# A change to a kernel

A Trainium2 kernel in Tile. Each change is traced through the code before it is run; then its result is given, and at the end why.

## The inputs

From the reference program:

~~~python
kernel_name = 'mk_adaln_ffn_d2_seqx_r4_59dd1c'
~~~

The reference program's inputs, by name, type and shape:

~~~text
x: float32 [8, 256, 512]
itok_Bx257_0_4111: int32 [8, 257]
itok_B_37_3939: int32 [8]
itok_B_0_6: int32 [8]
L0_cond_Wq: float32 [512, 512]
L0_cond_Wk: float32 [256, 512]
L0_cond_Wv: float32 [256, 512]
L0_cond_Wo: float32 [512, 512]
L0_cond_q_norm_scale: float32 [64]
L0_cond_k_norm_scale: float32 [64]
L0_cond_k_blocks: float32 [4112, 4, 16, 64]
L0_cond_v_blocks: float32 [4112, 4, 16, 64]
L0_ffn_gate_w: float32 [8, 512]
L0_ffn_W: float32 [512, 512]
L0_ffn_atoms: float32 [64, 4096]
L0_ffn_expert_atom_weights: float32 [8, 64]
L0_ffn_importance: float32 [8, 4096]
L0_ffn_mask_idx: int32 [4096]
L1_cond_W: float32 [512, 512]
L1_cond_A: float32 [8, 16, 512]
L1_cond_Bm: float32 [8, 512, 16]
L1_cond_scalings: float32 [8]
L1_ffn_gate_w: float32 [512, 8]
L1_ffn_fc1_w: float32 [8, 512, 512]
L1_ffn_fc1_b: float32 [8, 512]
L1_ffn_fc2_w: float32 [8, 512, 512]
L1_ffn_fc2_b: float32 [8, 512]
L1_ffn_alpha: float32 [8]
~~~

## The kernel

This version passes the check below. Parts that the changes do not touch are left out, as marked.

~~~python
from contextlib import ExitStack
import concourse.bass as bass
import concourse.tile as tile
from concourse import mybir
from concourse.masks import make_identity
from concourse._compat import with_exitstack
F32 = mybir.dt.float32
I32 = mybir.dt.int32
F32R = mybir.dt.float32r
BF16 = mybir.dt.bfloat16
AF = mybir.ActivationFunctionType
ALU = mybir.AluOpType
# ... lines 13 to 16 left out
B, T, D = 8, 256, 512
N = B * T
NT = N // P
NTB = N // 512
KC = D // P
# ... lines 22 to 28 left out
NS = 4096
NSC = NS // P
ATOMS = 64
# ... lines 32 to 49 left out
def two_layer_kernel(ctx: ExitStack, tc: tile.TileContext, io: dict, out: list):
# ... lines 51 to 135 left out
    def dispatch(oh, ps, tag, fill=lambda n: None, hot=None, meanwhile=lambda: None):
# ... lines 137 to 166 left out
        nc.vector.tensor_scalar(ends[0][:, 4:], size, MAGIC * P, None, ALU.subtract)
        base = route.tile([P, E], F32, name="base")
        nc.vector.tensor_tensor(base, pr[:, 0, :], ends[0][:, 4:], ALU.subtract)
# ... lines 170 to 177 left out
        slot = route.tile([P, NT, E], F32, name="slot")
# ... lines 179 to 189 left out
        first = route.tile([P, 2 * NT], F32, name="first")
        nc.vector.tensor_scalar(
            first, pos, P / 2 - 0.5, MAGIC * P, ALU.subtract, ALU.add
        )
        nc.vector.tensor_scalar(first, first, MAGIC * P, None, ALU.subtract)
        first_b = route.tile([P, 2 * NT], BF16, name="first_b")
        nc.vector.tensor_copy(first_b, first)
        q = route.tile([P, 2 * NT], BF16, name="q")
        nc.vector.tensor_tensor(q, pos, first, ALU.subtract)
# ... lines 199 to 206 left out
        for k in range(CUT):
            ks = slice(k * step, (k + 1) * step)
# ... lines 209 to 274 left out
    def split(dst, src, lo_eng=None):
        hi, lo = dst
        nc.scalar.copy(hi, src)
        (lo_eng or nc.vector).tensor_tensor(lo, src, hi, ALU.subtract)
# ... lines 279 to 284 left out
    def half_tile(pool, tag="big", name="half"):
        return pool.tile([P, 2, KC, D], F32R, name=name, tag=tag)
    def gate_weights(wg, raw, gate_name, pool, ps, tag):
        gw = pool.tile([P, KC, E], F32, name="gw")
        nc.sync.dma_start(gw, io[gate_name].rearrange("(c p) e -> p c e", p=P))
        nc.gpsimd.memset(wg.bitcast(F32), 0.0)
        pw = ps.tile([P, KC, E], F32, name="pw", tag=tag)
        for m in range(KC):
            for k in range(KC):
                nc.tensor.matmul(
                    pw[:, m, :],
                    raw[:, k, m * P : (m + 1) * P],
# ... lines 297 to 301 left out
    def sum_logits(lg, g, tb, ps, tag):
# ... lines 303 to 307 left out
        nc.vector.tensor_reduce(
            lg[:, 4 * tb : 4 * tb + 4, :],
# ... lines 310 to 313 left out
    big = ctx.enter_context(tc.tile_pool(name="big", bufs=10))
    keep = ctx.enter_context(tc.tile_pool(name="keep", bufs=2))
    def big_tile(name, dtype=F32):
        return big.tile([P, 8 * D], dtype, name=name, tag="big")
    with ExitStack() as att:
# ... lines 319 to 327 left out
        nc.sync.dma_start(kv_i, io["kv_lens"].partition_broadcast(P))
        kvf = ap.tile([P, B], F32, name="kvf")
        slot_i = ap.tile([P, B], I32, name="slot_i")
        xsrc = io["xT"].rearrange("(c p) n -> p c n", p=P)
# ... lines 332 to 337 left out
        def slot(n):
            nonlocal now
            now = n
            for _, f in sorted(slot_work.pop(n, []), key=lambda work: work[0]):
                f()
        def split_later(dst, src):
            hi, lo = dst
            later(1, lambda: nc.scalar.copy(hi, src))
            later(2, lambda: nc.vector.tensor_tensor(lo, src, hi, ALU.subtract), 3)
        with ExitStack() as proj:
# ... lines 348 to 354 left out
            pst = proj.enter_context(tc.tile_pool(name="pst", bufs=2, space=PSUM))
            wq = [big.tile([P, KC, 1024], F32R, name=f"wq{a}", tag="big") for a in range(2)]
            wsrc = io["wqkvT"].rearrange("(c p) o -> p c o", p=P)
# ... lines 358 to 360 left out
            nc.sync.dma_start(inv, io["inv_freq"].partition_broadcast(P))
# ... lines 362 to 367 left out
            for n, src in enumerate(("q_scale", "k_scale")):
                nc.sync.dma_start(gain[:, n, :], io[src].partition_broadcast(P))
            wo_raw = stage[1][:, KC:]
            nc.sync.dma_start(wo_raw, io["wo"].rearrange("(c p) o -> p c o", p=P))
            zero = dp.tile([P, 2, E], F32, name="zero")
            nc.vector.memset(zero[:, 0, :], 0.0)
            nc.scalar.copy(zero[:, 1, :], zero[:, 0, :])
# ... lines 375 to 392 left out
            early = big.tile([P, 8, 512], F32, name="early", tag="big")
            w0 = early[:, KC:]
            trig = [P, NT, HALF]
            ang, turn, wrap = (
                early[:, n].rearrange("p (i d) -> p i d", d=HALF) for n in range(3)
            )
            def reduce_angles():
# ... lines 400 to 406 left out
                nc.vector.tensor_scalar(turn, turn, MAGIC, None, ALU.subtract)
                for c in (C1, C2):
                    nc.vector.scalar_tensor_tensor(ang, turn, -c, ang, ALU.mult, ALU.add)
            def cosine_angles():
# ... lines 411 to 414 left out
                both = early[:, :2].rearrange("p n f -> p (n f)")
                nc.vector.tensor_scalar(both, both, PI_CLAMP, -PI_CLAMP, ALU.min, ALU.max)
                nc.vector.tensor_scalar(gain, gain, 1.0, None, ALU.add)
            def sines():
                both = early[:, :2].rearrange("p n f -> p (n f)")
                nc.scalar.activation(aux[:, :2].rearrange("p n f -> p (n f)"), both, AF.Sin)
                nc.sync.dma_start(w0, io["w0T"].rearrange("(c p) o -> p c o", p=P))
            reduce_angles()
            C.update(constants(wp))
            for k in range(KC):
# ... lines 425 to 427 left out
                for n, raw in enumerate((stage[0][:, KC + k, :], stage[1][:, k, :])):
                    ns = slice(n * 512, (n + 1) * 512)
                    split((wq[0][:, k, ns], wq[1][:, k, ns]), raw)
            cosine_angles()
            gain4 = gain.rearrange("p n (v d) -> p (n v) d", v=2)
            def rotation(tb):
                full = [P, 4, 4, HALF]
                for n in range(2):
                    nc.vector.tensor_tensor(
                        turned_gain[:, n].rearrange("p i n (v d) -> p i (n v) d", v=2),
                        gain4[:, None, :, :].to_broadcast(full),
                        trigs[:, 1 - n, 4 * tb : 4 * tb + 4, None, :].to_broadcast(full),
# ... lines 440 to 442 left out
            def load_tables():
                for b in range(B):
                    v = nc.sync.value_load(slot_i[0:1, b : b + 1], min_val=0, max_val=NBLK)
                    nc.sync.dma_start(
                        tab_i[:, b, :],
                        io["table"][b : b + 1, bass.ds(v, NW)]
# ... lines 449 to 462 left out
            def tables():
# ... lines 464 to 503 left out
                    c0 = c * P // BLOCK
                    nc.vector.tensor_tensor(
                        mine[:, :, c, :], dth, tab[:, :, c0 : c0 + ND], ALU.mult
                    )
                yield
                nc.vector.tensor_reduce(krow, mine, AX.X, ALU.add)
                nc.vector.scalar_tensor_tensor(
                    krow,
                    krow,
                    float(BLOCK),
                    off[:, :, None].to_broadcast([P, B, NCK]),
                    ALU.mult,
                    ALU.add,
                )
                yield
                cand16 = idxp.tile([P, B, NCAND], F32, name="cand16")
                nc.vector.tensor_scalar(
                    cand16, tab[:, :, WIN // BLOCK :], float(BLOCK), None, ALU.mult
                )
                nc.vector.tensor_copy(cfirst, cand16)
                yield
                nc.vector.tensor_tensor(cfirst[:, :, 0], cfirst[:, :, 0], low, ALU.add)
                nc.vector.tensor_scalar(clast, cand16, float(BLOCK - 1), None, ALU.add)
                nc.vector.scalar_tensor_tensor(
                    clast[:, :, NCAND - 1],
                    low,
                    -1.0,
                    cand16[:, :, NCAND - 1],
                    ALU.add,
                    ALU.add,
                )
                yield
                nc.vector.tensor_copy(shift, j_i)
                nc.vector.scalar_tensor_tensor(
                    shift, shift, FAR, cand16, ALU.add, ALU.subtract
                )
                yield
                nc.vector.tensor_tensor(
                    shift, shift, low[:, :, None].to_broadcast([P, B, NCAND]), ALU.subtract
                )
                yield
            def find_rows(b, room, part):
                if part == 0:
                    found[b] = room() if callable(room) else room
                m = found[b]
                if part < NCK:
                    row = krow[:, b, part : part + 1]
                    nc.vector.scalar_tensor_tensor(
                        m[:, part, :], clast_r, row, shift_r, ALU.is_ge, ALU.mult
                    )
                    nc.vector.scalar_tensor_tensor(
                        m[:, part, :], cfirst_r, row, m[:, part, :], ALU.is_le, ALU.mult
                    )
                    return
                w = win[:, b, :]
                nc.vector.tensor_reduce(w, m, AX.X, ALU.max)
                has = ap.tile([P, 2, NCK], F32, name="has", bufs=2)
                nc.vector.tensor_scalar(has[:, 0, :], w, 0.5, SKIP, ALU.is_gt, ALU.mult)
                nc.vector.tensor_scalar(has[:, 1, :], w, 0.5, SKIP, ALU.is_lt, ALU.mult)
                nc.vector.tensor_tensor(w, w, krow[:, b, :], ALU.add)
                nc.vector.tensor_tensor(has[:, 0, :], has[:, 0, :], krow[:, b, :], ALU.add)
                nc.vector.tensor_scalar(w, w, -FAR, 0.0, ALU.add, ALU.max)
                nc.vector.tensor_scalar(idx_old[:, b, :], has[:, 0, :], 0.0, None, ALU.max)
                nc.vector.tensor_tensor(idx_new[:, b, :], w, has[:, 1, :], ALU.add)
            def gather(b, chunks, new):
                if b not in kv_of:
                    kv_of[b] = big_tile("kv")
                for c in chunks:
                    rows_c = kv_of[b][:, c * KV : (c + 1) * KV]
                    if new:
                        gathered(rows_c, kv_new, idx_new[:, b, c : c + 1], N - 1)
                    else:
                        gathered(
                            rows_c, io["cache"], idx_old[:, b, c : c + 1], NPOOL * BLOCK - 1
                        )
            flat = delta_d[: D * D, :].rearrange("(c p r) e -> c p r e", p=P, r=D)
            w0e = []
            def delta_base(i):
                k, r = i // 4, (i % 4) * P
                if i == 0:
# ... lines 584 to 590 stand in the diff
                if i % 4 == 3:
                    nc.sync.dma_start(flat[k], w0e[k])
            eaw = dp.tile([E, 2, ATOMS], F32, name="eaw")
            imp = dp.tile([P, NSC, E], F32, name="imp")
            mix = dp.tile([P, 2, E], F32R, name="mix")
            atoms = {}
            weighted = dp.tile([P, NSC, E], F32, name="weighted")
            w3 = dp.tile([P, NSC, 3, E], BF16, name="w3")
            mcol_i = dp.tile([P, NSC], I32, name="mcol_i")
            mcol = dp.tile([P, NSC], F32, name="mcol")
            place = dp.tile([P, NSC], F32, name="place")
            count = dp.tile([P, NSC], F32, name="count")
            sums = ap.tile([P, NSC, E], F32, name="sums")
            put = ap.tile([P, NSC], I32, name="put")
            def load_delta_inputs():
                nc.sync.dma_start(eaw[:, 0, :], io["eaw"])
                nc.sync.dma_start(imp, io["impT"].rearrange("(k p) e -> p k e", p=P))
                nc.sync.dma_start(mcol_i, io["mask_idx"].rearrange("(k p) -> p k", p=P))
            emx = dp.tile([E, 1], F32, name="emx")
            esm = dp.tile([E, 1], F32, name="esm")
            def delta_exps():
                nc.vector.tensor_reduce(emx, eaw[:, 0, :], AX.X, ALU.max, negate=True)
                nc.scalar.activation(
                    eaw[:, 0, :], eaw[:, 0, :], AF.Exp, bias=emx, accum_out=esm
                )
                nc.scalar.activation(imp, imp, AF.Exp, scale=-1.0)
            def delta_shares():
                nc.vector.reciprocal(esm, esm)
                nc.vector.tensor_scalar(eaw[:, 0, :], eaw[:, 0, :], esm, None, ALU.mult)
                nc.vector.tensor_copy(eaw[:, 1, :], eaw[:, 0, :])
            def delta_mix():
                pe = atoms["pe"] = psd.tile([P, E], F32, name="pe", tag="pd")
                nc.tensor.transpose(
                    pe, eaw.rearrange("e a k -> e (a k)"), ident[:E, :E]
                )
            def delta_mix_split():
                split((mix[:, 0, :], mix[:, 1, :]), atoms["pe"])
            def delta_sigmoid(n):
                if n == 0:
                    nc.vector.tensor_scalar(imp, imp, 1.0, None, ALU.add)
                else:
                    nc.vector.reciprocal(imp, imp)
            CUTS = 8
            def atoms_load(q):
                if q == 0:
                    atoms["raw"] = big_tile("atoms_raw")
                    atoms["two"] = big_tile("atoms_two", F32R)
                    atoms["ps"] = psd.tile([P, NSC, 2 * E], F32, name="pw", tag="pd")
                qs = slice(q * NS // CUTS, (q + 1) * NS // CUTS)
# ... lines 640 to 650 stand in the diff
                for k in range(q * NSC // CUTS, (q + 1) * NSC // CUTS):
                    nc.tensor.matmul(
                        atoms["ps"][:, k, :],
                        atoms["two"][:, k * P : (k + 1) * P],
                        mix.rearrange("p a e -> p (a e)"),
                        start=True,
                        stop=True,
                    )
            def delta_weights():
                nc.vector.tensor_reduce(
                    weighted,
                    atoms["ps"].rearrange("p k (a e) -> p k e a", a=2),
                    AX.X,
                    ALU.add,
                )
                yield
                nc.vector.tensor_tensor(weighted, weighted, imp, ALU.mult)
                for n in range(3):
                    nc.vector.tensor_copy(w3[:, :, n, :], weighted)
                    if n < 2:
                        nc.vector.tensor_tensor(
                            weighted, weighted, w3[:, :, n, :], ALU.subtract
                        )
                    yield
            def delta_places():
                atoms["row"] = big_tile("mrow", I32)
                nc.sync.dma_start(atoms["row"], io["mask_idx"].partition_broadcast(P))
                nc.vector.tensor_scalar(mcol, mcol_i, -1.0, None, ALU.mult)
                yield
                half_i = dp.tile([P, NSC], I32, name="half_i")
                nc.vector.tensor_scalar(half_i, mcol_i, 9, None, ALU.logical_shift_right)
                drow = dp.tile([P, NSC], F32, name="drow")
                yield
                nc.vector.tensor_copy(drow, half_i)
                nc.vector.tensor_scalar(half_i, mcol_i, D - 1, None, ALU.bitwise_and)
                yield
                nc.vector.tensor_copy(place, half_i)
                nc.vector.scalar_tensor_tensor(
                    place, place, float(D), drow, ALU.mult, ALU.add
                )
                yield
            GR = NSC // 4
            psm_of, same_of = {}, {}
            HG = GR // 2
            def find_same(n):
                tmp = xraw[:, 0, :].rearrange("p (k s) -> p k s", s=P)
                for k in range(HG):
                    kk = n * HG + k
                    nc.scalar.activation(
                        tmp[:, k, :],
                        atoms["row"][:, kk * P : (kk + 1) * P],
                        AF.Square,
                        bias=mcol[:, kk : kk + 1],
                    )
                same = same_of[n] = dw.tile([P, HG, P], BF16, name="same")
                nc.scalar.activation(same, tmp, AF.Relu, bias=1.0, scale=-1.0)
            def count_same(n):
                junk = dw.tile([P, HG, P], BF16, name="junk", bufs=1)
                nc.vector.tensor_tensor(
                    junk,
                    same_of[n],
                    C["above"][:, None, :].to_broadcast([P, HG, P]),
                    ALU.mult,
                )
                nc.vector.tensor_reduce(
                    count[:, n * HG : (n + 1) * HG], junk, AX.X, ALU.add
                )
            def sum_same(n):
                q, half = divmod(n, 2)
                if half == 0:
                    psm_of[q] = psd.tile([P, GR, 3, E], F32, name="psm")
                same = same_of.pop(n)
                for k in range(HG):
                    nc.tensor.matmul(
                        psm_of[q][:, half * HG + k].rearrange("p n e -> p (n e)"),
                        same[:, k, :],
                        w3[:, n * HG + k].rearrange("p n e -> p (n e)"),
                        start=True,
                        stop=True,
                    )
            def put_sums(q):
                ks = slice(q * GR, (q + 1) * GR)
# ... lines 733 to 758 left out
            lo_, hi_ = slice(0, HALF), slice(HALF, HD)
# ... lines 760 to 763 left out
            def job(n):
                i, (h0, h1) = jobs[n]
                return i, slice(h0, h1), h1 - h0, h0 == 0, h1 == NH
            def products(n):
                i, hs, nh, has_q, has_k = job(n)
                cols = slice((i % 4) * P, (i % 4 + 1) * P)
# ... lines 770 to 781 left out
            def squares(n):
# ... lines 783 to 787 left out
                if has_k:
                    nc.scalar.copy(s["row"][:, NH:, :], s["pq"][:, NH:, :])
# ... lines 790 to 792 left out
                rs = s["rs"] = qp.tile([P, NH], F32, name="rs")
                nc.vector.tensor_reduce(rs[:, hs], s["qn"][:, hs], AX.X, ALU.add)
                nc.vector.tensor_scalar(
                    rs[:, hs], rs[:, hs], 1.0 / HD, EPS, ALU.mult, ALU.add
                )
                nc.scalar.activation(rs[:, hs], rs[:, hs], AF.Sqrt)
            def scaled(n):
                i, hs, nh, has_q, has_k = job(n)
                s = state[n]
                rs = s["rs"]
                nc.vector.reciprocal(rs[:, hs], rs[:, hs])
                nc.vector.tensor_tensor(
                    s["qn"][:, hs],
                    s["pq"][:, hs, :],
                    rs[:, hs, None].to_broadcast([P, nh, HD]),
                    ALU.mult,
                )
                s["qb"] = qp.tile([P, NH, HD], F32, name="qb", bufs=1)
                for m, (lo, hi) in enumerate((QUERIES, KEYS)):
                    if not (has_q, has_k)[m]:
                        continue
                    full = [P, hi - lo, HD]
                    for eng, dst, t in ((nc.gpsimd, "qb", 1), (nc.vector, "row", 0)):
                        eng.tensor_tensor(
                            s[dst][:, lo:hi, :],
                            s["qn"][:, lo:hi, :],
                            turned_gain[:, t, i % 4, m, None, :].to_broadcast(full),
                            ALU.mult,
                        )
            def rotated(n):
                i, hs, nh, has_q, has_k = job(n)
                s = state[n]
                row, qb = s["row"], s["qb"]
                nc.vector.tensor_tensor(
                    row[:, hs, lo_], row[:, hs, lo_], qb[:, hs, hi_], ALU.subtract
                )
                nc.vector.tensor_tensor(
                    row[:, hs, hi_], row[:, hs, hi_], qb[:, hs, lo_], ALU.add
                )
                if has_k:
                    rows_i = kv_new[i * P : (i + 1) * P, :]
                    twice = rows_i[:, : 2 * G * HD].rearrange(
                        "p (g v d) -> p g v d", v=2, d=HD
                    )
                    for v in range(2):
                        nc.sync.dma_start(twice[:, :, v, :], row[:, H:NH, :])
                    nc.sync.dma_start(
                        rows_i[:, 2 * G * HD :],
                        row[:, NH:, :].rearrange("p h d -> p (h d)"),
                    )
            def q_split(n):
                s = state[n]
                q2 = s["q2"] = qp.tile([P, H, 2, HD], F32R, name="q2")
                split((q2[:, :, 0, :], q2[:, :, 1, :]), s["row"][:, :H, :], nc.gpsimd)
            def q_turn(n):
                s = state[n]
                s["pt"] = [pst.tile([P, 4, P], F32R, name="pt") for _ in range(2)]
                for h in range(H):
                    nc.tensor.transpose(
                        s["pt"][h // 4][:, h % 4, :],
                        s["q2"][:, h].rearrange("p a d -> p (a d)"),
                        ident_r,
                    )
            def q_put(n):
                i = jobs[n][0]
                if i % 4 == 0:
                    QTs.append(big.tile([P, H, 512], F32R, name="QT", tag="big"))
                cols = slice((i % 4) * P, (i % 4 + 1) * P)
                for u in range(2):
                    nc.scalar.copy(
                        QTs[i // 4][:, 4 * u : 4 * u + 4, cols], state[n]["pt"][u]
                    )
            def x_load(tb, k):
                if k == 0:
                    x2s.append(half_tile(big, name="x2"))
                raw = xraw[:, k, :]
                nc.sync.dma_start(raw, xsrc[:, k, tb * 512 : (tb + 1) * 512])
            def x_first(tb, k):
                nc.scalar.copy(x2s[tb][:, 0, k, :], xraw[:, k, :])
            def x_second(tb, k):
# ... lines 873 to 879 stand in the diff
                atoms["gate"] = gate_weights(wg0, wo_raw, "gate0T", wp, psd, "pd")[1]
            def steps_of(generator, where, slots):
                for n in slots:
                    plan(where, n, next, generator)
            load_delta_inputs()
            load_tables()
            plan(last, 0, delta_exps)
            plan(last, 0, sines)
            plan(last, 0, rotation, 0)
            plan(last, 1, nc.vector.tensor_copy, ident_r, ident)
            plan(last, 1, delta_shares)
            plan(first, 2, delta_mix)
            plan(last, 2, delta_mix_split)
            plan(last, 2, gate_products)
            plan(last, 3, lambda: atoms["gate"]())
            plan(middle, 2, delta_sigmoid, 0)
            plan(middle, 4, delta_sigmoid, 1)
            steps_of(tables(), middle, (3, 3, 5, 5, 6, 6, 7, 7, 8, 8, 9))
            for tb in range(1, NTB):
# ... lines 899 to 923 stand in the diff
            for b in range(2):
                for part in range(NCK + 1):
                    plan(last, 13 + 2 * b + part // 3, find_rows, b, found_room, part)
                plan(last, 15 + 2 * b, gather, b, range(NCK), False)
            NJ = len(jobs)
            for n in range(NJ + 4):
                slot(n)
                for f in first.pop(n, []):
                    f()
                if 0 <= n - 3 < NJ and job(n - 3)[3]:
                    q_turn(n - 3)
                if n < NJ:
# ... lines 936 to 945 stand in the diff
                    f()
                if 0 <= n - 1 < NJ:
                    scaled(n - 1)
                if 0 <= n - 3 < NJ and job(n - 3)[3]:
# ... lines 950 to 956 stand in the diff
        sp = att.enter_context(tc.tile_pool(name="sp", bufs=2))
        ps_o = att.enter_context(tc.tile_pool(name="ps_o", bufs=3, space=PSUM))
        ps_w = att.enter_context(tc.tile_pool(name="ps_w", bufs=1, space=PSUM))
        ps_p = att.enter_context(tc.tile_pool(name="ps_p", bufs=2, space=PSUM))
        ps_s = att.enter_context(tc.tile_pool(name="ps_s", bufs=2, space=PSUM))
        WU = 3 * P
        band = wop.tile([P, WU], F32, name="band")
        nc.gpsimd.memset(band, 0.0)
        nc.gpsimd.affine_select(
            out=band,
            in_=band,
            compare_op=ALU.is_gt,
            fill=NEG,
            base=0,
            pattern=[[1, WU]],
            channel_multiplier=-1,
        )
        nc.gpsimd.affine_select(
            out=band,
            in_=band,
            compare_op=ALU.is_ge,
            fill=NEG,
            base=WIN,
            pattern=[[-1, WU]],
            channel_multiplier=1,
        )
        key_i = sp.tile([P, 2 * WIN], I32, name="key_i", tag="hrow")
        nc.gpsimd.iota(key_i, pattern=[[1, 2 * WIN]], base=-WIN, channel_multiplier=0)
        keyf = wop.tile([P, 2 * WIN], F32, name="keyf")
        nc.vector.tensor_scalar(keyf, key_i, HUGE, None, ALU.mult)
        edge = wop.tile([P, 2, B], F32, name="edge")
        nc.vector.tensor_scalar(edge[:, 0, :], kvf, HUGE, None, ALU.mult)
        nc.vector.tensor_scalar(
            edge[:, 1, :], kvf, float(1 - NBLK * BLOCK), -HUGE, ALU.add, ALU.mult
        )
        steps = [(b, t, u) for b in range(B) for t in range(T // P) for u in range(2)]
        NH4 = 4 * len(steps)
        LAG = 4
        ks_of, e_of, pT_of = {}, {}, {}
        oTs = []
        lg0 = route.tile([P, NT, E], F32, name="lg")
        def key_stack(b, c):
            if c == 0:
                ks_of[b] = big.tile([P, 2, G, 2 * WIN], F32R, name="KS", tag="big")
            pk = ps_o.tile([P, G, P], F32, name="pk", tag="ps_o")
            for g in range(G):
                key = kv_of[b][:, c * KV + g * P : c * KV + (g + 1) * P]
                nc.tensor.transpose(pk[:, g, :], key, ident)
            split_later([ks_of[b][:, a, :, c * P : (c + 1) * P] for a in range(2)], pk)
        def mask_of(b, t):
            return kv_of[b][:, NCK * KV + t * WU : NCK * KV + (t + 1) * WU]
        def masks(b):
            near = sp.tile([P, 2 * WIN], F32, name="near", bufs=1)
            nc.vector.tensor_scalar(
                near, keyf, -1.0, edge[:, 1, b : b + 1], ALU.mult, ALU.add
            )
            nc.vector.scalar_tensor_tensor(
                near, keyf, edge[:, 0, b : b + 1], near, ALU.add, ALU.min
            )
            nc.vector.tensor_scalar(near, near, 0.0, None, ALU.min)
            for t in range(T // P):
                nc.gpsimd.tensor_tensor(
                    mask_of(b, t), band, near[:, t * P : t * P + WU], ALU.add
                )
        def scores(s):
            n, h = divmod(s, 4)
            b, t, u = steps[n]
            e = e_of[s] = sp.tile([P, WU], F32, name="e", bufs=LAG + 1)
            mn = sp.tile([P, 1], F32, name="mn", bufs=LAG + 1)
            sm = sp.tile([P, 1], F32, name="sm", bufs=LAG + 1)
            cols = slice((b % 2) * T + t * P, (b % 2) * T + (t + 1) * P)
            ps = ps_s.tile([P, WU], F32, name="ps")
            for a in range(2):
                nc.tensor.matmul(
                    ps,
                    QTs[b // 2][:, 4 * u + h, cols],
                    ks_of[b][:, a, 2 * u + h // 2, t * P : t * P + WU],
                    start=(a == 0),
                    stop=(a == 1),
                )
# ... lines 1037 to 1050 left out
        def turned(s):
# ... lines 1052 to 1057 left out
            e_of.pop(s)
            later(1, lambda: nc.scalar.copy(pT_of[n][:, h // 2, :, h % 2, :], pp))
        def values(n):
# ... lines 1061 to 1074 left out
            cols = slice((b % 2) * T + t * P, (b % 2) * T + (t + 1) * P)
# ... lines 1076 to 1079 left out
        def gate_block(tb):
            pg = ps_o.tile([P, 512], F32, name="pg", tag="ps_o")
            for k in range(KC):
                for a in range(2):
                    nc.tensor.matmul(
                        pg,
                        wg0[:, k, :],
                        oTs[tb][:, a, k, :],
# ... lines 1088 to 1091 left out
            later(1, lambda: nc.scalar.copy(g, pg[: 2 * E, :]))
# ... lines 1093 to 1096 left out
        def wo_load():
            wo["raw"] = big.tile([P, KC, D], F32, name="woT_raw", tag="big")
            nc.sync.dma_start(wo["raw"], io["woT"].rearrange("(c p) o -> p c o", p=P))
            wo["T"] = half_tile(big, name="woT")
        def wo_split(k):
            split((wo["T"][:, 0, k, :], wo["T"][:, 1, k, :]), wo["raw"][:, k, :], nc.gpsimd)
        def put_row(ph, i):
            hrow = sp.tile([P, D], F32, name="hrow", tag="hrow")
            nc.scalar.copy(hrow, ph)
            nc.sync.dma_start(h_d[i * P : (i + 1) * P, :], hrow)
        def wo_parts(n):
            nonlocal wo_done
            woT = wo["T"]
            for m in range(wo_done, wo_done + n):
                i, k = divmod(m, KC)
                oT = oTs[i // 4]
                cols = slice((i % 4) * P, (i % 4 + 1) * P)
# ... lines 1114 to 1122 left out
                if k == KC - 1:
                    later(1, lambda i=i: put_row(wo_ps.pop(i), i))
# ... lines 1125 to 1128 left out
        def delta_load(k):
            draw[k] = big_tile("draw")
            for half in range(2):
                cut = slice(half * 4 * D, (half + 1) * 4 * D)
# ... lines 1133 to 1137 left out
        def delta_split(k, r, lo_eng):
            rs = slice(r * P, (r + 1) * P)
# ... lines 1140 to 1147 left out
        def between(b, i):
# ... lines 1149 to 1165 left out
            tb = b // 2 - 1
            if tb >= 0:
                if b % 2 == 0:
                    if i == 9:
                        pend["g"] = gate_block(tb)
                    if i == 14:
                        sum_logits(lg0, pend["g"], tb, ps_o, "ps_o")
                if tb < 2 and (i % 2 == 0 or i == 15) and wo_done < 4 * KC * (tb + 1):
# ... lines 1174 to 1203 left out
        assert added == NSC
# ... lines 1205 to 1210 left out
        def fill(n):
            nonlocal filled
            for _ in range(n):
# ... lines 1214 to 1218 left out
                if todo:
                    todo.pop(0)()
# ... lines 1221 to 1234 left out
        nc.vector.tensor_tensor(co0[:, 1, :], top0[:, 1, :], top0[:, 0, :], ALU.subtract)
# ... lines 1236 to 1243 left out
    slots = ctx.enter_context(tc.tile_pool(name="slots", bufs=1))
    cs = ctx.enter_context(ExitStack())
    held = cs.enter_context(tc.tile_pool(name="held", bufs=1))
    def transposed(src, dst, cols):
        pt = ps_t.tile([P, KC, P], F32, name="pt", tag="pt")
# ... lines 1249 to 1252 left out
    def load_raw(src, k, pool, eng):
        raw = pool.tile([P, E, D], F32R, name="raw", tag="big")
        for e in range(0, E, PIECE):
            last = eng.dma_start(raw[:, e : e + PIECE].bitcast(F32), src[k][:, e : e + PIECE])
        return raw, last
    def split_raw(raw, lo_eng=None):
        hi = big.tile([P, E, D], F32R, name="hi", tag="big")
        for e in range(0, E, PIECE):
            es = slice(e, e + PIECE)
            split((hi[:, es], raw[:, es]), raw[:, es].bitcast(F32), lo_eng)
        return hi, raw
    def slot_tile(r, j):
        t = rows.tile([P, D + 8], F32, name="hs", tag="hs", bufs=4)
        at = t[0:1, D : D + 1].bitcast(I32)
        nc.gpsimd.tensor_copy(at, r["expert"][0:1, j : j + 1])
        return t[:, :D], at
    def expert_products(r, js, fetch, parts, finish, after_chunk=None):
        todo = []
        for j in js:
# ... lines 1272 to 1274 left out
            transposed(hs, hT, slice(0, P))
            v = nc.tensor.value_load(at, min_val=0, max_val=E - 1)
            py = ps_m.tile([P, D], F32, name="py", tag="pm")
# ... lines 1278 to 1289 left out
        for j, hT, v, py, at in todo:
            finish(j, py, at)
        return last
    def condition_weights():
        c = {}
        raw = big.tile([P, 2 * KC, D], F32, name="w1_raw", tag="big")
        nc.sync.dma_start(raw[:, :KC], io["w1T"].rearrange("(c p) o -> p c o", p=P))
        nc.sync.dma_start(raw[:, KC:], io["w1"].rearrange("(c p) o -> p c o", p=P))
        w1 = half_tile(big, name="w1")
        split((w1[:, 0], w1[:, 1]), raw[:, :KC])
        c["w1"] = w1
        c["raw"] = raw[:, KC:]
        for name, src in (("b", "b_rows"), ("a", "aT"), ("bT", "bT")):
            t = held.tile([P, D], F32, name=f"{name}_raw")
            c[name] = t
            if name == "bT":
                nc.sync.dma_start(t, io[src])
            else:
                nc.sync.dma_start(
                    t.rearrange("p (c r) -> p c r", c=KC),
                    io[src].rearrange("(c p) r -> p c r", p=P),
                )
        ad_i = held.tile([P, B], I32, name="ad_i")
        nc.sync.dma_start(ad_i, io["adapter_idx"].partition_broadcast(P))
# ... lines 1314 to 1321 left out
        nc.sync.dma_start(scal, io["scal_rows"])
# ... lines 1323 to 1330 left out
    fc = {n: io[f"{n}_w"].rearrange("e (c p) o -> c p e o", p=P) for n in ("fc1", "fc2")}
# ... lines 1332 to 1334 left out
    with ExitStack() as moe:
# ... lines 1336 to 1341 left out
        def put_y(j, py, at):
            yrow = rows.tile([P, D], F32, name="yrow")
            nc.any.tensor_copy(yrow, py)
# ... lines 1345 to 1349 left out
        with tc.issue_after(last.ins):
            wg1 = held.tile([P, KC, P], F32R, name="wg1")
            gw1, gate_split = gate_weights(wg1, cond["raw"], "gate1", held, ps_m, "pm")
# ... lines 1353 to 1366 left out
    route = cs.enter_context(tc.tile_pool(name="route1", bufs=1))
# ... lines 1368 to 1380 left out
    def fetch(i):
# ... lines 1382 to 1386 left out
        nc.sync.dma_start(xt, io["x"][i * P : (i + 1) * P, :])
# ... lines 1388 to 1391 left out
    def combine(i, xt, yas):
# ... lines 1393 to 1400 left out
        pt = ps_t.tile([P, KC, P], F32, name="pt", tag="pt")
        for k in range(KC):
            nc.tensor.transpose(pt[:, k, :], xt[:, k * P : (k + 1) * P], ident)
        cols = slice((i % 4) * P, (i % 4 + 1) * P)
        hi, lo = (x1Ts[i // 4][:, a, :, cols] for a in range(2))
        nc.scalar.copy(hi, pt)
        return lambda: nc.vector.tensor_tensor(lo, pt, hi, ALU.subtract)
    def adapters(tb):
        x1T = x1Ts[tb]
# ... lines 1410 to 1419 left out
        for b in range(2):
            bs = slice(b * T, (b + 1) * T)
            nc.scalar.activation(
                xaf[:, bs], px[:, bs], AF.Copy, scale=use[:, 2 * tb + b : 2 * tb + b + 1]
            )
        xa = xa_all[:, tb]
        xas.append(xa)
        nc.scalar.copy(xa[:, 0], xaf)
        return lambda: nc.vector.tensor_tensor(xa[:, 1], xaf, xa[:, 0], ALU.subtract)
    def gate(tb):
        x1T, xa = x1Ts[tb], xas[tb]
# ... lines 1431 to 1439 left out
        nc.scalar.copy(g, pg[: 2 * E, :])
        return g
    filled = 0
    def condition(i):
        pc = ps_m.tile([P, D], F32, name="pcond", tag="pm")
        x1T, xa = x1Ts[i // 4], xas[i // 4]
        cols = slice((i % 4) * P, (i % 4 + 1) * P)
# ... lines 1447 to 1456 left out
        nc.scalar.copy(grow, pc)
# ... lines 1458 to 1460 left out
    if True:
        got = [fetch(i) for i in range(AHEAD)]
        lo = None
        for i in range(NT + 4):
# ... lines 1465 to 1472 left out
            tb = i // 4 - 1
            if tb >= 0:
                if i % 4 == 0:
                    xa_lo = adapters(tb)
# ... lines 1477 to 1480 left out
                elif i % 4 == 2:
                    g = gate(tb)
                else:
                    sum_logits(lg1, g, tb, ps_a, "pa")
                    if tb < NTB - 1:
# ... lines 1486 to 1490 left out
    def take_weights(k):
        raw, _ = load_raw(fc["fc1"], k, big, nc.gpsimd if k < 2 else nc.sync)
        hi = big.tile([P, E, D], F32R, name="hi", tag="big")
        weights.append((hi, raw))
        lo_eng = nc.gpsimd if k < 2 else nc.vector
        for e in range(0, E, PIECE):
            es = slice(e, e + PIECE)
            pieces.append(((hi[:, es], raw[:, es]), raw[:, es].bitcast(F32), lo_eng))
    def split_pieces(n):
        for _ in range(min(n, len(pieces))):
            split(*pieces.pop(0))
# ... lines 1502 to 1512 left out
    nc.vector.tensor_tensor(lg1, lg1, mx1[:, :, None].to_broadcast(full), ALU.subtract)
# ... lines 1514 to 1519 left out
    nc.sync.dma_start(alpha, io["alpha"].partition_broadcast(P))
    cpart = small.tile([P, 3, 2 * NT], BF16, name="cpart")
    def slot_weights():
# ... lines 1523 to 1535 left out
        for n in range(3):
            nc.vector.tensor_copy(cpart[:, n, :], cof)
            if n < 2:
                nc.vector.tensor_tensor(cof, cof, cpart[:, n, :], ALU.subtract)
# ... lines 1540 to 1571 left out
    with ExitStack() as moe:
# ... lines 1573 to 1577 left out
            return big.tile([P, E, D], F32, name=name, tag="big")
        def bias_load(name, t, e, eng):
            es = slice(e, e + PIECE)
            eng.dma_start(
                t[:, es].rearrange("p e d -> p (e d)"),
                io[name][es].rearrange("e d -> (e d)").partition_broadcast(P),
# ... lines 1584 to 1608 left out
        def add_y(j, py, at):
            yw = biased(py, at, b2)
            nc.scalar.activation(yw, yw, AF.Copy, scale=wslot[:, j : j + 1])
            for c in range(2):
                cs = slice(c * D // 2, (c + 1) * D // 2)
# ... lines 1614 to 1624 left out
        def next_weights(k):
            parts2.append(split_raw(raws[k]))
            if k + 1 < KC:
                raw, last = load_raw(fc["fc2"], k + 1, big, nc.sync)
                raws.append(raw)
# ... lines 1630 to 1668 left out
):
# ... lines 1670 to 1679 left out
    arrays = {
# ... lines 1681 to 1698 left out
        "atoms": L0_ffn_atoms,
# ... lines 1700 to 1717 left out
    io = {
# ... lines 1719 to 1725 left out
    with tile.TileContext(nc, schedule_with_timeline_sim=True) as tc:
        two_layer_kernel(tc, io, out)
# ... lines 1728 to 1730 left out
~~~

## The check

Each version is built for the chip and then run in the instruction-level simulator with its race detector on. The run must end, and the outputs must be finite and agree with the reference within bounds. A version can fail by a data race, a semaphore race, a deadlock, NaN or inf, wrong values, a read of memory that it has not written, or a refusal by the build. The simulator fills memory that was never written with NaN and refuses most reads of bytes that still belong to an earlier tile. Tile gives a tile its slot at its first write; tiles of one tag take their slots in the order in which the code first writes them, while other ready work may be reordered; a deadlock over slots is found when the kernel is built.

## Change 1, to the kernel above

~~~diff
--- before.py
+++ after.py
@@ -584,7 +584,7 @@
                     nc.sync.dma_start(delta_d[D * D :, :], zero)
                 if r == 0:
                     w0e.append(big.tile([P, D, E], F32, name="w0e", tag="big"))
-                nc.scalar.copy(
+                (nc.gpsimd.tensor_copy if i % 2 else nc.scalar.copy)(
                     w0e[k][:, r : r + P, :],
                     w0[:, k, r : r + P, None].to_broadcast([P, P, E]),
                 )
@@ -640,11 +640,13 @@
                 raw = atoms["raw"]
                 for a in range(2):
                     nc.sync.dma_start(raw[a * ATOMS : (a + 1) * ATOMS, qs], io["atoms"][:, qs])
-            def atoms_split(q):
+            def atoms_first(q):
+                qs = slice(q * NS // CUTS, (q + 1) * NS // CUTS)
+                nc.scalar.copy(atoms["two"][:, qs], atoms["raw"][:, qs])
+            def atoms_second(q):
                 qs = slice(q * NS // CUTS, (q + 1) * NS // CUTS)
                 raw, two = atoms["raw"], atoms["two"]
-                nc.scalar.copy(two[:, qs], raw[:, qs])
-                nc.gpsimd.tensor_tensor(
+                nc.vector.tensor_tensor(
                     two[ATOMS:, qs], raw[ATOMS:, qs], two[ATOMS:, qs], ALU.subtract
                 )
             def atoms_products(q):
@@ -873,7 +875,7 @@
                 nc.gpsimd.tensor_tensor(
                     x2s[tb][:, 1, k, :], xraw[:, k, :], x2s[tb][:, 0, k, :], ALU.subtract
                 )
-            first, middle, last = {}, {}, {}
+            first, second, third, middle, last = {}, {}, {}, {}, {}
             def plan(where, n, f, *args):
                 where.setdefault(n, []).append(lambda: f(*args))
             def gate_products():
@@ -899,25 +901,25 @@
                 for k in range(KC):
                     n = 4 * (tb - 1) + k
                     plan(last, max(n - 1, 0), x_load, tb, k)
-                    plan(last, max(n, 1), x_first, tb, k)
+                    plan(third, max(n, 1), x_first, tb, k)
                     plan(first, max(n, 1) + 1, x_second, tb, k)
                 plan(last, 4 * tb, rotation, tb)
             for i in range(4 * KC):
                 plan(last, 1 + i // 2, delta_base, i)
             for q in range(CUTS):
                 plan(last, 2, atoms_load, q)
-                n = 3 + 2 * q // 3
-                plan(last, n, atoms_split, q)
-                plan(first, n + 2, atoms_products, q)
-            steps_of(delta_places(), last, (8, 8, 9, 9))
-            steps_of(delta_weights(), last, (10, 10, 11, 11))
+                plan(second, 3 + q, atoms_first, q)
+                plan(middle, 3 + q, atoms_second, q)
+                plan(first, 4 + q, atoms_products, q)
+            steps_of(delta_places(), last, (11, 11, 11, 11))
+            steps_of(delta_weights(), last, (11, 12, 12, 13))
             for n in range(8):
-                plan(last, 10 + n, find_same, n)
-                plan(last, 11 + n, count_same, n)
-                plan(first, 12 + n, sum_same, n)
+                plan(last, 12 + n, find_same, n)
+                plan(last, 13 + n, count_same, n)
+                plan(first, 14 + n, sum_same, n)
                 if n % 2 == 1:
-                    plan(last, 12 + n, put_sums, n // 2)
-            for n in range(14, 20):
+                    plan(last, 14 + n, put_sums, n // 2)
+            for n in range(16, 20):
                 plan(last, n, add_delta, 1)
             found_room = aux[:, 6:].rearrange("p n f -> p (n f)")[:, : NCK * NCB]
             found_room = found_room.rearrange("p (c j) -> p c j", c=NCK)
@@ -936,10 +938,14 @@
                     products(n)
                 if 0 <= n - 1 < NJ:
                     squares(n - 1)
+                for f in second.pop(n, []):
+                    f()
                 if 0 <= n - 2 < NJ:
                     rotated(n - 2)
                     if job(n - 2)[3]:
                         q_split(n - 2)
+                for f in third.pop(n, []):
+                    f()
                 if 0 <= n - 1 < NJ:
                     norms(n - 1)
                 for f in middle.pop(n, []):
@@ -950,7 +956,7 @@
                     q_put(n - 3)
                 for f in last.pop(n, []):
                     f()
-            assert not first and not middle and not last
+            assert not any((first, second, third, middle, last))
             slot(now + 1)
         wop = att.enter_context(tc.tile_pool(name="wop", bufs=1))
         route = att.enter_context(tc.tile_pool(name="route", bufs=1))
~~~

### Trace

1. Hunks in order.
 - `delta_base`: odd `i` copies with `nc.gpsimd.tensor_copy`; touches `w0e[k]`, `w0` (`early`).
 - `atoms_split` becomes `atoms_first` (ScalarE copy) and `atoms_second` (VectorE subtract); touches `atoms_raw`, `atoms_two`.
 - Two new plan dicts, `second` and `third`.
 - `x_first` goes from `last` to `third`; touches `xraw`, `x2s`.
 - Atoms work is planned at 3+q (first and second) and 4+q (products).
 - `delta_places`, `delta_weights`, `find_same`, `count_same`, `sum_same` and `put_sums` move later. `add_delta` runs from `range(16, 20)`, four calls instead of six.
 - The loop pops `second` after `squares` and `third` after `rotated`; the assert covers all five dicts.

2. `delta_base` operands. For i=1: k=0, r=128, output `w0e[0][:, 128:256, :]`, input `w0[:, 0, 128:256, None].to_broadcast([P, P, E])`. Both are F32 tiles in SBUF from `big`; nothing is in PSUM, which GpSimd could not reach. A copy is an ordinary GpSimd operation, and each core handles its own 16 partitions on both sides. The source was loaded by DMA in `sines`, planned in `last[0]`; the first `delta_base` is in `last[1]`. The flush `nc.sync.dma_start(flat[k], w0e[k])` at i%4==3 reads bytes written by two engines. Tile derives a wait on each writer from the accesses, and the four r ranges (0, 128, 256, 384) still cover D=512. Closed.

3. Could the neighbouring GpSimd work race? In the same trip GpSimd runs `x_second`, the `qb` products and the `q_split` subtract, all on other tiles. Contention for the shared port costs time, not bytes.

4. `atoms_second` operands: `two[ATOMS:, qs]` and `raw[ATOMS:, qs]`, both starting at partition 64. The two SBUF inputs share a start quadrant, so the Trainium skill's hang condition in the VectorE page (two SBUF inputs starting in different quadrants) is not met. The output overlaps an input at identical addresses. `tensor_tensor` has no two-port mode, so no half-split ordering arises. The F32R output dtype is as in `split`, which already runs on VectorE.

5. Atoms order. NS=4096 and CUTS=8 give 512 columns each. q=0: `atoms_first` in `second[3]`, `atoms_second` in `middle[3]`, products in `first[4]`. q=4: 7, 7, 8. q=7: 10, 10, 11. Each product reads chunks k=4q..4q+3, columns 512q to 512q+511, exactly the slice written. Raw is loaded by `atoms_load` in `last[2]`, before `second[3]`. `mix` is split in `last[2]`. The tile `atoms["ps"]` is made in `last[2]` at q=0. All names are bound before use.

6. `delta_weights`. Its first stage reads all of `atoms["ps"]` at `last[11]`; the last product is in `first[11]`, earlier in the same trip. The generator has four yields: the reduce, then n=0, 1, 2. Slots 11, 12, 12, 13 put `w3[..., 2, :]` at `last[13]`. `sum_same(0)` is in `first[14]`. `imp` is finished in `middle[4]`. Closed by one trip of margin.

7. `delta_places` has four yields and four calls at 11. `mcol` and the row load therefore come before `find_same(0)` at `last[12]`. `place` is complete before `put_sums(0)` at `last[15]`. `count_same(n)` at 13+n precedes `put_sums` of its pair at 14+n. The gap between `find_same` and `sum_same` is 2 trips, as before, so at most the same number of `same` tiles is alive.

8. `xraw` reuse. `find_same` uses `xraw[:, 0, :]` as scratch from trip 12. The last x traffic on k=0 is `x_load(3,0)` at `last[7]`, `x_first` at `third[8]`, `x_second` at `first[9]`. All are earlier in code. For tb=1: loads at 0, 0, 1, 2 and first halves at `third` 1, 1, 2, 3, each after its load. For tb=3, k=3: load 10, first half 11, second half `first[12]`, ahead of `products(12)`. No value is missing here.

9. Slots of `big`, bufs=10. `atoms_raw` now lives to trip 10 and `atoms_two` to 11; `mrow` comes at 11 and ends at `find_same(7)`, trip 19. At trip 8 the visible tiles are wq0, wq1, early, x2(2), x2(3), raw, two, QT(0), QT(1) and w0e(3), ten. `stage` and `aux` are declared in omitted lines, so the exact total is not formable. Does a full pool close a cycle? A waiting x2(3) needs early or w0e(3) to end, which needs `delta_base(14)` and `(15)`; those need no new big slot and other ready work may pass. Likewise raw and two end through atoms work that takes no big slot. At trip 17 the second `kv` tile may wait on `mrow`, which now ends at 19. `find_same` uses `dw`, `xraw`, `mcol` and `mrow` only, and none depends on that gather. A delay, with no cycle in the printed lines.

10. Does every plan get popped? The loop runs n in `range(NJ + 4)`. The latest plan is now `put_sums(3)` at 21 and `sum_same(7)` at `first[21]`, so NJ must be at least 18. `jobs` is in an omitted line. With NT=16 and every job whole, NJ would be 16, the last trip 19, and the assert would stop the build. But `job` returns `has_q` and `has_k`, and the code guards on each, so some row blocks are split into a keys job and a queries job, which makes NJ exceed 16. How far is not printed.

11. `add_delta`. Four calls at 16..19 replace six at 14..19. The first chunks need `put_sums(0)`, at 15, so each is filled before use; four is under GR=8. `assert added == NSC` needs 28 more instead of 26 from `between` or its neighbours, and those lines are omitted. Whether that code is driven by count or by a fixed table cannot be seen.

12. Weighing. No operand is illegal, no read precedes its write, and no race appears under Tile's tracked dependencies. The riskiest new access is the VectorE read and write of `two[ATOMS:, qs]` between the ScalarE copy and the matmul, closed by `plan(first, 4 + q, atoms_products, q)` after `plan(middle, 3 + q, atoms_second, q)`. The remaining doubts are two build-time asserts (trips up to 21, and the total of 32 adds) and slot pressure in `big`; all depend on unseen lines. The forecast is a pass, with a build refusal as the main alternative.

Verdict before the run: it passes the check (chance of passing: 72 in 100).

### Result

The version deadlocked.

~~~text
DeadlockException: Deadlock detected!
Tile x2_905 (needed by I-963, InstTensorCopy from kernel.py::873) is waiting for a slot of tag 'big' of pool 'big' (bufs=10); all of that tag's slots are held by QT_585, QT_902, atoms_raw_492, atoms_two_493, aux_145, early_146, w0e_907, wq0_107, wq1_108, x2_590.
Tile pt_994 (needed by I-996, InstMatmult from kernel.py::853) is waiting for a slot of tag 'pt' (without tag= or offset=, a tile's tag is its name) of pool 'pst' (bufs=2); all of that tag's slots are held by pt_915, pt_916.
If the tiles on a line above must be live at the same time, raise bufs= for their tag or give some of them another tag.
  line 1732, in kernel: with tile.TileContext(nc, schedule_with_timeline_sim=True) as tc:
~~~

## Trying a fix

The first line names `x2_905`, the fourth x tile, first written by `x_first(3, 0)`. All ten slots are held; `atoms_raw` and `atoms_two` are among the holders because the split of chunk 7 moved from trip 7 to trip 10. `x_first` stands in `third[8]`, while `delta_base(14)` and `(15)`, which end `w0e_907`, come only in `last[8]`. The waiting ScalarE copy likely holds back the later ScalarE copies, `delta_base(14)` and `q_put`; the second line's `pt_915` and `pt_916` therefore stay held. Step 9 let that work pass. A repair must end a `big` tile before `third[8]`. Putting the last two copies in `last[7]` does so and keeps the new atoms timetable. `mrow` now ends at 19, yet `gather(1)` stayed at 17, so it moves by two as well.

~~~diff
--- before.py
+++ after.py
@@ -906,5 +906,5 @@
                 plan(last, 4 * tb, rotation, tb)
             for i in range(4 * KC):
-                plan(last, 1 + i // 2, delta_base, i)
+                plan(last, min(1 + i // 2, 7), delta_base, i)
             for q in range(CUTS):
                 plan(last, 2, atoms_load, q)
@@ -927,5 +927,5 @@
                 for part in range(NCK + 1):
                     plan(last, 13 + 2 * b + part // 3, find_rows, b, found_room, part)
-                plan(last, 15 + 2 * b, gather, b, range(NCK), False)
+                plan(last, 15 + 4 * b, gather, b, range(NCK), False)
             NJ = len(jobs)
             for n in range(NJ + 4):
~~~

All four copies into the fourth `w0e` and its flush now precede `third[8]`, so that slot comes free for x2(3) with no later ScalarE work. No tile starts earlier than before. `gather(1)` in `last[19]` follows `find_same(7)` and reads finished indices; the loop reaches trip 21, since the build got past its asserts. The risk is the total of `big` slots in trips 15 to 19, where the job order and the home of `xraw` are not printed. Chance of passing: 77 in 100.

The patched version passed the check.

The run confirms the cure for x2(3), in the simulator and not on a chip; it did not separate the two hunks. The move of `gather(1)` from trip 17 to 19 is therefore unproven, and whether it is needed rests on slot totals in left-out lines. Ending a `big` tile before `third[8]` is one repair and not, as said above, a must: `x_first(3, 0)` could also be put behind the copies that free a slot, which was not run. The patch keeps the whole change. It gives up the spread of the last two `delta_base` pairs over trips 7 and 8, and two trips of lead for `gather(1)`.

## Why change 1 failed

The message gives the first half of the rule: a tag cannot have more live tiles than `bufs`. The second half is inferred from the order of the code: on an engine that issues its instructions in the order written, a write that waits for a slot must not stand ahead of all the work that could free one.

Before the change, `n = 3 + 2 * q // 3` put the last `atoms_split` at `last[7]`, so the raw atoms tile could end before x2(3) was first written at `last[8]`. The pass with `delta_base(14)` and `(15)` ahead of `third[8]` fits a cycle through ScalarE.

On a chip. The build stops while the instructions are being ordered, so no program exists and nothing reaches a chip.

The trace in hindsight. Step 9 went wrong. Its ten at trip 8 included x2(3) but left out aux, which the message shows under this tag and which `found_room = aux[:, 6:]` uses as late as trip 13 and beyond. It then assumed that "other ready work may pass".

It noted the new end of the raw atoms at trip 10, but did not set it and the old end, trip 7, against x2(3)'s first write at 8. Nor did it place `x_first`, `q_put`, `delta_base(14)` and `atoms_first(6)` and `(7)` in order on ScalarE. In the changed code `x_first(3, 0)` stands ahead of `delta_base(14)`, of trip 8's `q_put` and of both atoms copies. It stood ahead of `delta_base(14)` before the change too, within `last[8]`, but then the raw atoms tile could already have ended. The patched version puts `delta_base(14)` and `(15)` in front of it.

The asserts doubted in steps 10 and 11 are no fault: the patched version keeps the trips up to 21 and the four `add_delta` calls, and it passes.

To carry over. When a change delays the last reader of a tile in a nearly full tag, compare the old and new end trips with the first write of every later tile of that tag. Then check whether all the work that could free a slot stands behind the waiting write on the same engine, or depends on it.
